# A change to a kernel

A Trainium2 kernel in raw Bass for eight cores. Each change is traced through the code before it is run; then its result is given, and at the end why.

## The inputs

From the reference program:

~~~python
kernel_name = 'mk_recurrent_d1_jaxref_1024_42da5b'
def setup_inputs(seed: int = 0):
    np.random.seed(seed)
    _w = jnp.asarray
    def _L0_attn_setup():
        import jax, jax.numpy as jnp
        import numpy as np
        DIM_IN, DIM_OUT, DIM_INNER = (1024, 1024, 512)
        key = jax.random.key(seed)
        k1, k2, k3, k4 = jax.random.split(key, 4)
        x = jax.random.normal(k1, (4, 2048, DIM_IN), dtype=jnp.float32)
        w_qkv = jax.random.uniform(k2, (DIM_INNER * 3, DIM_IN), dtype=jnp.float32, minval=-1.0, maxval=1.0) / np.sqrt(DIM_IN)
        w_out = jax.random.uniform(k3, (DIM_OUT, DIM_INNER), dtype=jnp.float32, minval=-1.0, maxval=1.0) / np.sqrt(DIM_INNER)
        b_out = jax.random.uniform(k4, (DIM_OUT,), dtype=jnp.float32, minval=-1.0, maxval=1.0) / np.sqrt(DIM_INNER)
        return {'x': x, 'w_qkv': w_qkv, 'w_out': w_out, 'b_out': b_out}
    _L0_attn_in = _L0_attn_setup()
    def _L0_ffn_setup():
        import jax, jax.numpy as jnp
        import numpy as np
        DIM = 1024
        HIDDEN = 3072
        SCALE = 1.0 / 127.0
        def _dequant(w_int, dtype):
            return w_int.astype(dtype) * jnp.asarray(SCALE, dtype)
        key = jax.random.key(seed)
        k_x, k_g, k_u, k_d = jax.random.split(key, 4)
        x = jax.random.normal(k_x, (4, 2048, DIM), dtype=jnp.float32)
        w_gate = jax.random.randint(k_g, (HIDDEN, DIM), -127, 128, dtype=jnp.int32)
        w_up = jax.random.randint(k_u, (HIDDEN, DIM), -127, 128, dtype=jnp.int32)
        w_down = jax.random.randint(k_d, (DIM, HIDDEN), -127, 128, dtype=jnp.int32)
        return {'x': x, 'w_gate': w_gate, 'w_up': w_up, 'w_down': w_down}
    _L0_ffn_in = _L0_ffn_setup()
    _d = {
        "L0_attn_x": _L0_attn_in["x"],
        "L0_attn_w_qkv": _L0_attn_in["w_qkv"],
        "L0_attn_w_out": _L0_attn_in["w_out"],
        "L0_attn_b_out": _L0_attn_in["b_out"],
        "L0_ffn_w_gate": _L0_ffn_in["w_gate"],
        "L0_ffn_w_up": _L0_ffn_in["w_up"],
        "L0_ffn_w_down": _L0_ffn_in["w_down"],
    }
    _x0 = _d["L0_attn_x"]
    _d["L0_attn_x"] = jax.random.normal(jax.random.fold_in(jax.random.key(seed), 1), (8, 2048, 1024), dtype=_x0.dtype)
    del _x0
    return _d
~~~

## The kernel

This version passes the check below. Parts that the changes do not touch are left out, as marked.

~~~python
import math
import contextlib
import numpy as np
import concourse.bass as bass
import concourse.mybir as mybir
import concourse.bass_utils as _bu
from concourse.bass_utils import run_bass_kernel_spmd
F32 = mybir.dt.float32
FP16 = mybir.dt.float16
I32 = mybir.dt.int32
AF = mybir.ActivationFunctionType
ALU = mybir.AluOpType
AX = mybir.AxisListType
T = 2048
D = 1024
DQ = 512
HID = 3072
NT = T // 128
KD = D // 128
KQ = DQ // 128
EPS = 1e-5
C_ATT = 1.0 / math.sqrt(DQ)
C127 = 1.0 / 127.0
C127SQ = 1.0 / (127.0 * 127.0)
NEG = -1.0e30
SA = 64.0
SP = 16.0
SG = 1.0 / 16.0
SD = 64.0
SH = 1.0 / 512.0
ENGINES = ("sy", "gp", "te", "ve", "se")
A11, A12, A22, S1, S2, S3, S4 = range(7)
LEFT = {1: A11, 2: A12, 3: S4, 4: A22, 5: S1, 6: S2, 7: S3}
B11, B12, B21, B22 = range(4)
T1, T2, T3, N4 = range(4)
RIGHT = {1: ("b", B11), 2: ("b", B21), 3: ("b", B22), 4: ("t", N4),
         5: ("t", T1), 6: ("t", T2), 7: ("t", T3)}
NTB = 4
NCELL = 6
CELL_STEPS = [("g", 1), ("g", 6), ("g", 5), ("u", 1), ("u", 6), ("u", 5), ("g", 2),
              ("g", 3), ("g", 7), ("u", 2), ("u", 3), ("u", 7), ("g", 4), ("u", 4)]
DOWN_STEPS = [1, 6, 5, 2, 7, 3, 4]
NSLOT = NCELL * len(CELL_STEPS) + NCELL * len(DOWN_STEPS)
NGRP = NSLOT // 2
RING = 11
class Queues:
    def __init__(self):
        self.ops = {e: [] for e in ENGINES}
        self.cnt = {}
        self.seen = {e: {} for e in ENGINES}
    def sem(self, name):
        self.cnt[name] = 0
    def wait(self, eng, *toks):
        for tok in toks:
            if tok is None:
                continue
            sem, val = tok
            assert 0 < val <= self.cnt[sem], (eng, tok, self.cnt[sem])
            if self.seen[eng].get(sem, 0) < val:
                self.seen[eng][sem] = val
                self.ops[eng].append(("w", sem, val))
    def op(self, eng, fn, inc=True):
        sem = {"te": "pe", "ve": "ve", "se": "se", "gp": "gp"}[eng]
        self.ops[eng].append(("c", fn, sem if inc else None, 1))
        if not inc:
            return None
        self.cnt[sem] += 1
        return (sem, self.cnt[sem])
    def dma(self, eng, out, in_, sem):
        self.ops[eng].append(("c", lambda e: e.dma_start(out=out, in_=in_), sem, 16))
        self.cnt[sem] += 16
        return (sem, self.cnt[sem])
    def tok(self, sem):
        return (sem, self.cnt[sem])
def build_program():
    nc = bass.Bass("TRN2", target_bir_lowering=False)
    x_d = nc.dram_tensor("x", [T, D], F32, kind="ExternalInput")
    wqkvT_d = nc.dram_tensor("wqkvT", [D, 3 * DQ], F32, kind="ExternalInput")
    woutT_d = nc.dram_tensor("woutT", [DQ, D], F32, kind="ExternalInput")
    brow_d = nc.dram_tensor("brow", [1, D], F32, kind="ExternalInput")
    wprep_d = nc.dram_tensor("wprep", [3 * NCELL, 128, 4, 1024], I32, kind="ExternalInput")
    ident_d = nc.dram_tensor("ident", [128, 128], F32, kind="ExternalInput")
    mask_d = nc.dram_tensor("mask", [128, 128], F32, kind="ExternalInput")
    out_d = nc.dram_tensor("out", [T, D], F32, kind="ExternalOutput")
    sscr_d = nc.dram_tensor("sscr", [T, D], F32)
    xs_d = nc.dram_tensor("xs_scr", [8, 128, 2, 7, 4, 128], FP16)
    wst_d = nc.dram_tensor("wst_scr", [128, NSLOT, 1024], FP16)
    off = [16896]
    def place(name, shape, dtype, at=None):
        nbytes = int(np.prod(shape[1:])) * mybir.dt.size(dtype)
        o = off[0] if at is None else at
        o = (o + 31) // 32 * 32
        t = nc.alloc_sbuf_tensor_at(name, list(shape), dtype, offset=o)
        off[0] = max(off[0], o + nbytes)
        assert off[0] <= 229200, (name, off[0])
        return t.ap()
    ident = place("identf", [128, 128], F32)
    maskt = place("maskt", [128, 128], F32)
    bbc_off = (off[0] + 31) // 32 * 32
    b_bc = place("b_bc", [128, D], F32)
    brow = place("brow_s", [1, D], F32, at=bbc_off)
    ones1 = place("ones1", [1, 128], F32)
    st12 = place("st12", [128, 2, 12], F32)
    mv = place("mv", [128, 2, 2], F32)
    stdv = place("stdv", [128, 2], F32)
    inv = place("inv", [128, 2], F32)
    negmi = place("negmi", [128, 2], F32)
    negmax = place("negmax", [128, 1], F32)
    negcm = place("negcm", [128, 1], F32)
    rsum = place("rsum", [128, 1], F32)
    invr = place("invr", [128, 1], F32)
    epsb = place("epsb", [128, 1], F32)
    base = (off[0] + 31) // 32 * 32
    def at(kb):
        return base + int(kb * 1024)
    xnT = (place("xnT_hi", [128, NT, KD, 128], FP16, at=at(0)),
           place("xnT_lo", [128, NT, KD, 128], FP16, at=at(32)))
    qT = (place("qT_hi", [128, KQ, T], FP16, at=at(64)), place("qT_lo", [128, KQ, T], FP16, at=at(80)))
    kT = (place("kT_hi", [128, KQ, T], FP16, at=at(96)), place("kT_lo", [128, KQ, T], FP16, at=at(112)))
    vtk = (place("v_hi", [128, NT, DQ], FP16, at=at(128)), place("v_lo", [128, NT, DQ], FP16, at=at(144)))
    sfp = place("s_fp", [128, 4, 512], F32, at=at(72))
    ssp = place("s_sp", [128, 2, 4, 512], FP16, at=at(88))
    wvf = place("wvf", [128, KD, DQ], F32, at=at(96))
    wvh = place("wvh", [128, KD, DQ], FP16, at=at(112))
    wvl = place("wvl", [128, KD, DQ], FP16, at=at(120))
    R3 = 160
    xt = place("xt", [128, 2, D], F32, at=at(R3))
    xnsc = place("xnsc", [128, 2, D], F32, at=at(R3 + 8))
    pfull = place("pfull", [128, T], F32, at=at(R3))
    pT = (place("pT_hi", [128, NT, 128], FP16, at=at(R3 + 8)),
          place("pT_lo", [128, NT, 128], FP16, at=at(R3 + 12)))
    wqf = place("wqf", [128, 2, KD, 128], F32, at=at(R3 + 16))
    wqh = place("wqh", [128, 2, KD, 128], FP16, at=at(R3 + 24))
    wql = place("wql", [128, 2, KD, 128], FP16, at=at(R3 + 28))
    wo = (place("wo_hi", [128, KQ, D], FP16, at=at(R3 + 16)),
          place("wo_lo", [128, KQ, D], FP16, at=at(R3 + 24)))
    oaT = (place("oaT_hi", [128, KQ, 128], FP16, at=at(R3 + 33)),
           place("oaT_lo", [128, KQ, 128], FP16, at=at(R3 + 34)))
    oaf = place("oaf", [128, DQ], F32, at=at(R3 + 35))
    stl = place("stl", [128, D], F32, at=at(R3 + 37))
    wof = [place("wof_st", [128, D], F32, at=at(R3 + 37)),
           place("wof_st2", [128, D], F32, at=at(R3 + 33))]
    sbf = place("sbf", [128, KD, 128], F32, at=at(R3 + 33))
    pb = [place(f"pb{i}", [128, 4, 1024], FP16, at=at(28 + 8 * i)) for i in range(2)]
    tbuf = [place(f"tb{i}", [128, 4, 1024], FP16, at=at(44 + 8 * i)) for i in range(2)]
    xs = place("xs", [128, 2, 2, 7, 4, 128], FP16, at=at(0))
    ring_at = [28 + 4 * i for i in range(9)] + [64, 68]
    ring = [place(f"ring{i}", [128, 2, 1024], FP16, at=at(ring_at[i])) for i in range(RING)]
    fh = place("fh", [128, 7, 512], F32, at=at(72))
    g_s1 = place("g_s1", [128, 512], F32, at=at(86))
    g_s15 = place("g_s15", [128, 512], F32, at=at(88))
    g_u2 = place("g_u2", [128, 512], F32, at=at(90))
    g_c11 = place("g_c11", [128, 512], F32, at=at(92))
    u_s1 = place("u_s1", [128, 512], F32, at=at(94))
    hA = (place("hA_hi", [128, 7, 12, 256], FP16, at=at(96)),
          place("hA_lo", [128, 7, 12, 256], FP16, at=at(138)))
    u_s15 = place("u_s15", [128, 512], F32, at=at(180))
    u_u2 = place("u_u2", [128, 512], F32, at=at(182))
    d_s1 = [place(f"d_s1{i}", [128, 512], F32, at=at(184 + 2 * i)) for i in range(2)]
    d_g = [place(f"d_g{i}", [128, 512], F32, at=at(188 + 2 * i)) for i in range(2)]
    sx = [place(f"sx{i}", [128, 2, 512], F32, at=at(192 + 4 * i)) for i in range(2)]
    d_u2 = [fh[:, 3], fh[:, 4]]
    d_s15 = [fh[:, 5], fh[:, 6]]
    ps = nc.alloc_psum_tensor("ps", [128, 4096], F32).ap()
    psA = ps[:, 0:2048]
    psB = ps[:, 2048:3072]
    psC = ps[:, 3072:4096]
    def bank(b):
        return ps[:, b * 512:(b + 1) * 512]
    k = Queues()
    sems = (["pe", "ve", "se", "gp", "dC", "dX0", "dX1", "dWq0", "dWq1", "dWv", "dWo", "dS",
             "dP0", "dP1", "dQ0", "dQ1", "dZ0", "dZ1", "dXS", "dL0", "dL1"]
            + [f"dO{i}" for i in range(8)]
            + [f"rg{i}" for i in range(RING)])
    for s in sems:
        k.sem(s)
    def copy(eng, out, in_, scale=None):
        if eng == "se":
            if scale is None:
                return k.op("se", lambda e: e.activation(out, in_, AF.Copy))
            return k.op("se", lambda e: e.activation(out, in_, AF.Copy, scale=scale))
        return k.op("ve", lambda e: e.tensor_copy(out, in_))
    def tt(out, a, b, op):
        return k.op("ve", lambda e: e.tensor_tensor(out, a, b, op))
    def stt(out, a, sc, b, op0, op1):
        return k.op("ve", lambda e: e.scalar_tensor_tensor(out, a, sc, b, op0, op1))
    def mm(out, lhsT, rhs, start, stop, inc=False, shared=False):
        return k.op("te", lambda e: e.matmul(out, lhsT, rhs, start=start, stop=stop,
                                             skip_group_check=shared), inc=inc)
    def mm_group(out, terms):
        n = len(terms)
        tok = None
        for j, (lhsT, rhs) in enumerate(terms):
            tok = mm(out, lhsT, rhs, j == 0, j == n - 1, inc=(j == n - 1))
        return tok
    def three(a, b):
        return [(a[0], b[0]), (a[0], b[1]), (a[1], b[0])]
    k.dma("sy", ident, ident_d.ap(), "dC")
    k.dma("sy", maskt, mask_d.ap(), "dC")
    t_const = k.dma("sy", brow, brow_d.ap(), "dC")
    k.op("ve", lambda e: e.memset(ones1, 1.0))
    t_ones = k.op("ve", lambda e: e.memset(epsb, EPS))
    k.wait("te", t_const, t_ones)
    for n in range(2):
        t_b = mm(psB[:, n * 512:(n + 1) * 512], ones1, brow[:, n * 512:(n + 1) * 512], True, True, inc=(n == 1))
    k.wait("ve", t_b)
    ve_bbc = copy("ve", b_bc, psB)
    x_r = x_d.ap().rearrange("(i p) d -> i p d", p=128)
    wq_r = wqkvT_d.ap().rearrange("(c p) e -> p c e", p=128)
    order = []
    for z in range(8):
# ... lines 212 to 225 left out
    def wq_load(mi):
        if mi >= 2:
            k.wait("sy", wsplit[mi - 2])
        wq_tok[mi] = k.dma("sy", wqf[:, mi % 2], wq_r[:, :, mi * 128:(mi + 1) * 128], f"dWq{mi % 2}")
    def w_split(mi):
        k.wait("ve", wq_tok[mi])
        if mi >= 2:
            k.wait("ve", wuse[mi - 2])
        t = k.op("ve", lambda e: e.tensor_scalar_mul(wqh[:, mi % 2], wqf[:, mi % 2], SA))
        k.wait("ve", t)
        wsplit[mi] = stt(wql[:, mi % 2], wqf[:, mi % 2], SA, wqh[:, mi % 2], ALU.mult, ALU.subtract)
    def wv_split(lo, hi):
        k.wait("ve", t_wv)
        t = k.op("ve", lambda e: e.tensor_scalar_mul(wvh[:, lo:hi], wvf[:, lo:hi], SA))
        k.wait("ve", t)
        return stt(wvl[:, lo:hi], wvf[:, lo:hi], SA, wvh[:, lo:hi], ALU.mult, ALU.subtract)
    def next_bank():
        b = qk_rr[0] % 4
        qk_rr[0] += 1
        k.wait("te", *qk_free.get(b, ()))
        return b
    def evac_split(b, src, dst_hi, dst_lo, before=()):
        k.wait("se", k.tok("pe"), *before)
        t = copy("se", dst_hi, src)
        k.wait("ve", t, *before)
        qk_free[b] = (tt(dst_lo, src, dst_hi, ALU.subtract),)
    def v_group(hh, tc, ready):
        k.wait("te", ready, t_wvs)
        b = next_bank()
        cols = slice(hh * 256, (hh + 1) * 256)
        terms = []
        for kc in range(KD):
            terms += three([xnT[0][:, tc, kc], xnT[1][:, tc, kc]], [wvh[:, kc, cols], wvl[:, kc, cols]])
        src = bank(b)[:, 0:256]
        mm_group(src, terms)
        evac_split(b, src, vtk[0][:, tc, cols], vtk[1][:, tc, cols])
    def qk_group(mi, n, ready, before=()):
        k.wait("te", ready, wsplit[mi])
        b = next_bank()
        terms = []
        for kc in range(KD):
            terms += three([wqh[:, mi % 2, kc], wql[:, mi % 2, kc]],
                           [xnT[0][:, 4 * n:4 * n + 4, kc], xnT[1][:, 4 * n:4 * n + 4, kc]])
        mm_group(bank(b), terms)
        dst = qT if mi < 4 else kT
        cols = slice(n * 512, (n + 1) * 512)
        evac_split(b, bank(b), dst[0][:, mi % 4, cols], dst[1][:, mi % 4, cols], before)
    wq_load(0)
    wq_load(1)
    def ln_chain(i):
# ... lines 276 to 288 left out
        t = k.op("ve", lambda e: e.tensor_scalar(negmi[:, p:p + 1], mv[:, p, 0:1], inv[:, p:p + 1], -1.0,
                                                 ALU.mult, ALU.mult))
# ... lines 291 to 295 left out
        if i + 2 < NT:
            k.wait("sy", se_ln[i])
            x_tok[i + 2] = k.dma("sy", xt[:, p], x_r[order[i + 2]], f"dX{p}")
    spill_tok = [None]
    def xn_evac_even(i):
        j = order[i]
        for half in range(2):
            cs = slice(4 * half, 4 * half + 4)
            src = psC[:, half * 512:(half + 1) * 512].rearrange("p (c n) -> p c n", c=4)
            k.wait("se", pe_tr_half[i][half])
            t = copy("se", xnT[0][:, j, cs], src)
            k.wait("ve", t)
            xn_evac[i] = tt(xnT[1][:, j, cs], src, xnT[0][:, j, cs], ALU.subtract)
    def xn_evac_odd(i):
# ... lines 310 to 320 left out
        lo, hi = psC[:, 0:512], psC[:, 512:1024]
# ... lines 322 to 327 left out
        t2 = tt(sfp[:, 1], sfp[:, 0], lo, ALU.subtract)
        k.wait("ve", t2)
        t4 = tt(sfp[:, 3], hi, sfp[:, 1], ALU.subtract)
        ps_free[i - 1] = t4
# ... lines 332 to 336 left out
        for hl in range(2):
            k.wait("gp", xn_evac[i - 1])
            k.dma("gp", xs_d.ap()[z, :, hl, 0:2], xnT[hl][:, z].rearrange("p (a c) n -> p a c n", a=2), f"dZ{z % 2}")
            k.wait("gp", xn_evac[i])
            k.dma("gp", xs_d.ap()[z, :, hl, 2], xnT[hl][:, j, 4:8], f"dZ{z % 2}")
            k.wait("gp", t_lo)
            spill_tok[0] = k.dma("gp", xs_d.ap()[z, :, hl, 3:7],
                                 ssp[:, hl].rearrange("p s (c n) -> p s c n", c=4), f"dZ{z % 2}")
# ... lines 345 to 350 left out
    for i in range(NT):
        k.wait("te", se_ln[i])
        pst = psC if i % 2 == 0 else psB
        if i == 1:
            k.wait("te", ve_bbc)
        if i >= 2:
            k.wait("te", ps_free[i - 2], xn_evac[i - 2])
        halves = []
        for half in range(2):
# ... lines 360 to 391 left out
    for mi in range(2, 8):
# ... lines 393 to 397 left out
        if mi + 2 < 8:
            wq_load(mi + 2)
    p1_done = (k.tok("ve"), k.tok("se"))
    pe_qkv = k.tok("pe")
    k.wait("gp", k.tok("dZ0"), k.tok("dZ1"), pe_qkv)
    for pr in range(2):
        xs_tok = k.dma("gp", xs[:, pr], xs_d.ap()[pr], "dXS")
    NUNIT = 3 * NCELL
    st_tok = [None] * NUNIT
    ld_tok = [None] * NUNIT
    def prep_load(u):
        if u >= 2:
            k.wait("gp", st_tok[u - 2])
        ld_tok[u] = k.dma("gp", pb[u % 2], wprep_d.ap()[u], f"dP{u % 2}")
    def prep_slot(u, pr):
        kind, c = u // NCELL, u % NCELL
        if kind == 2:
            return NCELL * len(CELL_STEPS) + NCELL * DOWN_STEPS.index(pr) + c
        return len(CELL_STEPS) * c + CELL_STEPS.index(("gu"[kind], pr))
    def prep_unit(u):
        b, t_ = pb[u % 2], tbuf[u % 2]
        k.wait("ve", ld_tok[u])
        if u >= 2:
            k.wait("ve", st_tok[u - 2])
        a1 = tt(t_[:, T1], b[:, B12], b[:, B11], ALU.subtract)
        tt(t_[:, T3], b[:, B22], b[:, B12], ALU.subtract)
        k.wait("ve", a1)
        a2 = tt(t_[:, T2], b[:, B22], t_[:, T1], ALU.subtract)
        k.wait("ve", a2)
        a4 = tt(t_[:, N4], b[:, B21], t_[:, T2], ALU.subtract)
        k.wait("sy", ld_tok[u], a4)
        for pr in range(1, 8):
            where, j = RIGHT[pr]
            src = (b if where == "b" else t_)[:, j]
            st_tok[u] = k.dma("sy", wst_d.ap()[:, prep_slot(u, pr)], src, f"dQ{u % 2}")
        if u + 2 < NUNIT:
            prep_load(u + 2)
    prep_load(0)
    prep_load(1)
    se_exp = [None] * NT
    ptr_done = [None] * NT
    pe_sc = [None] * NT
    tr_free = [p1_done, p1_done, None]
    stl_done = None
    stl_b4 = None
    tile_order = []
    for z in range(NT // 2):
        tile_order += [z, NT - 1 - z]
    pos = {g: z for z, g in enumerate(tile_order)}
    def nxt(i):
        return tile_order[pos[i] + 1] if pos[i] + 1 < NT else None
    def prv(i):
        return tile_order[pos[i] - 1] if pos[i] else None
    def scores(i):
        ncols = (i + 1) * 128
        if prv(i) is None:
            k.wait("te", *p1_done)
        else:
            k.wait("te", se_exp[prv(i)])
        qi = slice(i * 128, (i + 1) * 128)
        for b in range((ncols + 511) // 512):
            nb = min(512, ncols - b * 512)
            kj = slice(b * 512, b * 512 + nb)
            terms = []
            for kc in range(KQ):
                terms += three([qT[0][:, kc, qi], qT[1][:, kc, qi]], [kT[0][:, kc, kj], kT[1][:, kc, kj]])
            pe_sc[i] = mm_group(psA[:, b * 512:b * 512 + nb], terms)
    def softprep(j):
        ncols = (j + 1) * 128
        dg = psA[:, j * 128:(j + 1) * 128]
        k.wait("ve", pe_sc[j])
        t = tt(dg, dg, maskt, ALU.add)
        k.wait("ve", t)
        if prv(j) is not None:
            k.wait("ve", se_exp[prv(j)])
        t = k.op("ve", lambda e: e.reduce_max(negmax, psA[:, 0:ncols], axis=AX.X, negate=True))
        k.wait("ve", t)
        t = k.op("ve", lambda e: e.tensor_scalar_mul(negcm, negmax, C_ATT / (SA * SA)))
        k.wait("se", t)
        if prv(j) is not None:
            k.wait("se", ptr_done[prv(j)], invr_tok[0])
        se_exp[j] = k.op("se", lambda e: e.activation(pfull[:, 0:ncols], psA[:, 0:ncols], AF.Exp, bias=negcm,
                                                      scale=C_ATT / (SA * SA), accum_out=rsum))
    invr_tok = [None]
    scores(tile_order[0])
    softprep(tile_order[0])
    wo_r = woutT_d.ap().rearrange("(c p) o -> p c o", p=128)
    wo_lo = [None] * KQ
    for hw in range(KQ):
        if hw >= 2:
            k.wait("se", wo_lo[hw - 2])
        t = k.dma("se", wof[hw % 2], wo_r[:, hw], "dWo")
        k.wait("se", t, wsplit[7], wuse[7])
        t2 = copy("se", wo[0][:, hw], wof[hw % 2], scale=SD)
        k.wait("ve", t, t2)
        wo_lo[hw] = stt(wo[1][:, hw], wof[hw % 2], SD, wo[0][:, hw], ALU.mult, ALU.subtract)
    s_tok = None
    unit = 0
    extra = {1, 3, 5, 7}
    ring_tok = [None] * (NTB * NGRP)
    ring_use = [None] * (NTB * NGRP)
    def ring_load(n):
        if n >= NTB * NGRP:
            return
        gi = n % NGRP
        if n >= RING:
            k.wait("sy", ring_use[n - RING])
        elif n >= 9:
            k.wait("sy", k.tok("pe"))
        if n < RING:
            k.wait("sy", st_tok[NUNIT - 1], st_tok[NUNIT - 2])
        ring_tok[n] = k.dma("sy", ring[n % RING], wst_d.ap()[:, 2 * gi:2 * gi + 2], f"rg{n % RING}")
    for i in tile_order:
        k.wait("ve", se_exp[i], stl_done)
        t = k.op("ve", lambda e: e.reciprocal(invr, rsum))
        k.wait("ve", t)
        invr_tok[0] = k.op("ve", lambda e: e.tensor_scalar_mul(invr, invr, 1.0 / (SA * SP * SG * SD)))
        if nxt(i) is not None:
            scores(nxt(i))
        k.wait("te", se_exp[i])
        pT_ready = []
        slots = [psC[:, 0:512], psC[:, 512:1024], psB[:, 512:1024]]
        for g in range((i + 4) // 4):
            sl = g % 3
            if tr_free[sl] is not None:
                k.wait("te", *tr_free[sl])
            if sl == 2:
                k.wait("te", stl_done)
            jmax = min(4, i + 1 - g * 4)
            for j4 in range(jmax):
                j = g * 4 + j4
                o = slots[sl][:, j4 * 128:(j4 + 1) * 128]
                i_ = pfull[:, j * 128:(j + 1) * 128]
                t = k.op("te", lambda e, o=o, i_=i_: e.transpose(o, i_, ident), inc=(j4 == jmax - 1))
            src = slots[sl].rearrange("p (c n) -> p c n", c=4)[:, 0:jmax]
            gs = slice(g * 4, g * 4 + jmax)
            k.wait("se", t)
            t2 = copy("se", pT[0][:, gs], src, scale=SP)
            k.wait("ve", t2)
            done = stt(pT[1][:, gs], src, SP, pT[0][:, gs], ALU.mult, ALU.subtract)
            tr_free[sl] = (done,)
            pT_ready.append(done)
        ptr_done[i] = t
        k.wait("te", stl_b4)
        nmm = (i + 1) * 3
        m = 0
        for j in range(i + 1):
            if j % 4 == 0:
                k.wait("te", pT_ready[j // 4])
            for (pa, va) in three([pT[0][:, j], pT[1][:, j]], [vtk[0][:, j], vtk[1][:, j]]):
                t = mm(psB[:, 0:512], pa, va, m == 0, m == nmm - 1, inc=(m == nmm - 1))
                m += 1
        k.wait("se", t)
        t = copy("se", oaf, psB[:, 0:512])
        k.wait("te", t)
        oa_evac = []
        for mq in range(KQ):
            sl = mq % 3
            if tr_free[sl] is not None:
                k.wait("te", *tr_free[sl])
            o = slots[sl][:, 0:128]
            i_ = oaf[:, mq * 128:(mq + 1) * 128]
            t = k.op("te", lambda e, o=o, i_=i_: e.transpose(o, i_, ident))
            k.wait("se", t)
            t2 = copy("se", oaT[0][:, mq], o, scale=SG)
            k.wait("ve", t2)
            done = stt(oaT[1][:, mq], o, SG, oaT[0][:, mq], ALU.mult, ALU.subtract)
            tr_free[sl] = (done,)
            oa_evac.append(done)
        if nxt(i) is not None:
            softprep(nxt(i))
        k.wait("te", wo_lo[KQ - 1])
        for n2 in range(2):
            cols = slice(n2 * 512, (n2 + 1) * 512)
            for kc in range(KQ):
                k.wait("te", oa_evac[kc] if n2 == 0 else oa_evac[2])
                for q, (oa, wa) in enumerate(three([oaT[0][:, kc], oaT[1][:, kc]],
                                                   [wo[0][:, kc, cols], wo[1][:, kc, cols]])):
                    t = mm(psB[:, cols], oa, wa, kc == 0 and q == 0, kc == KQ - 1 and q == 2,
                           inc=(kc == KQ - 1 and q == 2))
        k.wait("ve", t, s_tok)
        stl_b4 = stt(stl[:, 0:512], psB[:, 0:512], invr, b_bc[:, 0:512], ALU.mult, ALU.add)
        stl_done = stt(stl[:, 512:1024], psB[:, 512:1024], invr, b_bc[:, 512:1024], ALU.mult, ALU.add)
        k.wait("sy", stl_done)
        s_tok = k.dma("sy", sscr_d.ap()[i * 128:(i + 1) * 128], stl, "dS")
        z = pos[i]
        for _ in range(2 if z in extra else 1):
            if unit < NUNIT:
                prep_unit(unit)
                unit += 1
        if z == NT - 2:
            assert unit == NUNIT
            for n in range(9):
                ring_load(n)
    ring_load(9)
    ring_load(10)
    free = {0: k.tok("se"), 1: k.tok("se"), 2: k.tok("se"), 3: k.tok("se"), 4: stl_done, 5: stl_done,
            6: tr_free[0][0], 7: tr_free[1][0]}
    se_att = k.tok("se")
    ve_att = k.tok("ve")
    pe_att = k.tok("pe")
    k.wait("se", pe_att, ve_att)
    k.wait("ve", pe_att, se_att)
    GB = {"g": (0, 1, 2), "u": (3, 4, 5)}
    DB = {1: (6, 7), 2: (6, 7), 6: (1, 4), 7: (1, 4), 4: (1, 4), 5: (2, 5), 3: (2, 5)}
    slot_no = [0]
    d_busy = {}
    h_ready = {}
    pe_down = None
    se_u2g = None
    def product(tb, kind, pr):
        b = GB[kind][{1: 0, 2: 0, 6: 1, 7: 1, 4: 1, 5: 2, 3: 2}[pr]]
        n, s = divmod(slot_no[0], 2)
        slot_no[0] += 1
        k.wait("te", ring_tok[n], xs_tok, free[b])
        c = LEFT[pr]
        for hp in range(2):
            o = bank(b)[:, hp * 256:(hp + 1) * 256]
            for kc in range(4):
                w = ring[n % RING][:, s, hp * 512 + kc * 128: hp * 512 + (kc + 1) * 128]
                for hl in range(2):
                    fin = hp == 1 and kc == 3 and hl == 1
                    t = mm(o, w, xs[:, :, hl, c, kc], pr in (1, 6, 5) and hp == 0 and kc == 0 and hl == 0,
                           fin, inc=fin, shared=True)
        if s == 1:
            ring_use[n] = t
            ring_load(n + RING)
        return t
    def tail_ops(c, tk):
        t_s1 = [None]
        def s12():
            k.wait("ve", tk["h21"], *d_busy.get("f34", ()))
            t = tt(fh[:, S1], u_s1, fh[:, A22], ALU.add)
            k.wait("ve", t, tk["h11"])
            t_s1[0] = tt(fh[:, S2], fh[:, S1], fh[:, A11], ALU.subtract)
        def s34():
            k.wait("ve", *d_busy.get("f56", ()))
            tk["s3"] = tt(fh[:, S3], fh[:, A11], u_s1, ALU.subtract)
            k.wait("ve", t_s1[0], tk["h12"])
            tk["s4"] = tt(fh[:, S4], fh[:, A12], fh[:, S2], ALU.subtract)
        def dst(hl, lo, hi):
            return hA[hl][:, lo:hi, 2 * c:2 * c + 2].rearrange("p s a n -> p s (a n)")
        def hi_a():
            k.wait("se", pe_down, tk["h22"], tk["h11"], tk["h12"])
            tk["ha"] = copy("se", dst(0, 0, 3), fh[:, 0:3])
        def hi_s():
            k.wait("se", tk["s4"])
            tk["hs"] = copy("se", dst(0, 3, 7), fh[:, 3:7])
        def lo_a():
            k.wait("ve", tk["ha"])
            tk["la"] = h_ready[(c, "a")] = tt(dst(1, 0, 3), fh[:, 0:3], dst(0, 0, 3), ALU.subtract)
        def lo_s():
            k.wait("ve", tk["hs"])
            h_ready[(c, "s")] = tt(dst(1, 3, 7), fh[:, 3:7], dst(0, 3, 7), ALU.subtract)
        return {0: [s12], 1: [s34, hi_a], 2: [lo_a, hi_s], 3: [lo_s]}
    def silu(out, in_, scale):
        return k.op("se", lambda e: e.activation(out, in_, AF.Silu, scale=scale))
    def cell(tb, c, tail, prev):
        tk = {}
        for idx, (kind, pr) in enumerate(CELL_STEPS):
# ... lines 658 to 688 left out
            else:
# ... lines 690 to 695 left out
                elif pr == 5:
                    k.wait("ve", t, tk["s1u"])
                    free[5] = tk["s15u"] = tt(u_s15, g, u_s1, ALU.add)
                elif pr == 2:
                    k.wait("ve", t, tk["sg11"], prev.get("ha"), prev.get("la"))
                    free[3] = tk["h11"] = stt(fh[:, A11], a, SH, g_c11, ALU.mult, ALU.mult)
                elif pr == 3:
                    k.wait("ve", t, tk["u2u"])
                    free[5] = x = tt(fh[:, A12], g, u_u2, ALU.add)
                    k.wait("ve", x, tk["sg12"])
                    tk["h12"] = stt(fh[:, A12], fh[:, A12], SH, g_u2, ALU.mult, ALU.mult)
                elif pr == 7:
                    k.wait("ve", t, tk["s15u"])
                    free[4] = x = tt(fh[:, A22], b, u_s15, ALU.add)
                    k.wait("ve", x, tk["sg22"])
                    tk["h22"] = stt(fh[:, A22], fh[:, A22], SH, g_s15, ALU.mult, ALU.mult)
                else:
                    k.wait("ve", t)
                    free[4] = x = tt(u_s1, b, u_s1, ALU.add)
                    k.wait("ve", x, tk["sg21"])
                    tk["h21"] = stt(u_s1, u_s1, SH, g_c11, ALU.mult, ALU.mult)
            for fn in tail.get(idx, ()):
                fn()
        return tk
    x_q = x_d.ap().rearrange("(i p) (b n) -> i b p n", p=128, b=2)
    s_q = sscr_d.ap().rearrange("(i p) (b n) -> i b p n", p=128, b=2)
    o_q = out_d.ap().rearrange("(i p) (b n) -> i b p n", p=128, b=2)
    blk_no = [0]
    sx_tok = {}
    sx_use = {}
    o_tok = {}
    all_blk = []
    for tb in range(NTB):
        for (ha, hb) in ((0, 0), (1, 1), (0, 1), (1, 0)):
            for j in range(2):
                all_blk.append((2 * tb + j + 8 * ha, hb))
    def sx_load(n):
        if n >= len(all_blk):
            return
        ti, hb = all_blk[n]
        if n >= 2:
            k.wait("gp", sx_use[n - 2])
        k.wait("gp", s_all)
        k.dma("gp", sx[n % 2][:, 0], s_q[ti, hb], f"dL{n % 2}")
        sx_tok[n] = k.dma("gp", sx[n % 2][:, 1], x_q[ti, hb], f"dL{n % 2}")
    s_all = k.tok("dS")
    sx_load(0)
    sx_load(1)
    def finish_block(buf, t_g):
        n = blk_no[0]
        blk_no[0] += 1
        ti, hb = all_blk[n]
        k.wait("ve", t_g, sx_tok[n])
        t = tt(buf, buf, sx[n % 2][:, 0], ALU.mult)
        k.wait("ve", t)
        sx_use[n] = t = tt(buf, buf, sx[n % 2][:, 1], ALU.add)
        k.wait("gp", t)
        o_tok[n] = k.dma("gp", o_q[ti, hb], buf, f"dO{n % 8}")
        sx_load(n + 2)
        return o_tok[n]
    SC = C127SQ / SH
    def down(tb, tail):
        nonlocal pe_down
        tk = {}
        for idx, pr in enumerate(DOWN_STEPS):
            banks = DB[pr]
            fresh = pr in (1, 6, 5)
            c = LEFT[pr]
            for u in range(NCELL):
                n, s = divmod(slot_no[0], 2)
                slot_no[0] += 1
                k.wait("te", ring_tok[n], free[banks[0]], free[banks[1]],
                       h_ready[(u, "a" if c < 3 else "s")])
                for hp in range(2):
                    w = ring[n % RING][:, s, hp * 512:(hp + 1) * 512]
                    for j in range(2):
                        for hl in range(2):
                            first = fresh and u == 0 and hp == 0 and hl == 0
                            fin = u == NCELL - 1 and hp == 1 and hl == 1
                            last = j == 1 and hl == 1 and hp == 1
                            t = mm(bank(banks[j]), hA[hl][:, c, 2 * u + hp, j * 128:(j + 1) * 128], w,
                                   first, fin, inc=last, shared=True)
                if s == 1:
                    ring_use[n] = t
                    ring_load(n + RING)
                if idx == 0 and u in tail:
                    for fn in tail[u]:
# ... lines 783 to 812 left out
    for tb in range(NTB):
# ... lines 814 to 819 left out
        if tb + 1 < NTB:
            k.wait("gp", pe_cells)
            for pr in range(2):
                t_xs = k.dma("gp", xs[:, pr], xs_d.ap()[2 * (tb + 1) + pr], "dXS")
# ... lines 824 to 826 left out
    for s in sems:
        if s.startswith("d") or s.startswith("rg"):
            k.wait("sy", k.tok(s))
    with contextlib.ExitStack() as stack:
        sem_objs = {s: stack.enter_context(nc.semaphore(s)) for s in k.cnt}
        block = stack.enter_context(nc.Block())
        def body(eng_name):
            def run(eng):
                for item in k.ops[eng_name]:
                    if item[0] == "w":
                        eng.wait_ge(sem_objs[item[1]], item[2])
                    else:
                        _, fn, inc, amt = item
                        ins = fn(eng)
                        if inc is not None:
                            ins.then_inc(sem_objs[inc], amt)
            return run
        block.sync(body("sy"))
        block.gpsimd(body("gp"))
        block.tensor(body("te"))
# ... lines 847 to 849 left out
_PROG_CACHE = {}
def _lay_gu(w):
    a = w.T.reshape(2, 4, 128, 2, NCELL, 2, 128)
    a = a.transpose(4, 2, 0, 3, 5, 1, 6)
    return a.reshape(NCELL, 128, 4, 1024)
def _lay_d(w):
    a = w.T.reshape(2, NCELL, 2, 128, 2, 512)
    a = a.transpose(1, 3, 0, 4, 2, 5)
    return a.reshape(NCELL, 128, 4, 1024)
# ... lines 859 to 868 left out
    ident = np.eye(128, dtype=np.float32)
# ... lines 870 to 884 left out
~~~

## The check

Each version is built for the chip and then run in the instruction-level simulator with its race detector on. The run must end, and the outputs must be finite and agree with the reference within bounds. A version can fail by a data race, a semaphore race, a deadlock, NaN or inf, wrong values, a read of memory that it has not written, or a refusal by the build. The simulator fills memory that was never written with NaN and refuses most reads of bytes that still belong to an earlier tile.

## Change 1, to the kernel above

~~~diff
--- before.py
+++ after.py
@@ -107,8 +107,8 @@
     negmi = place("negmi", [128, 2], F32)
     negmax = place("negmax", [128, 1], F32)
     negcm = place("negcm", [128, 1], F32)
-    rsum = place("rsum", [128, 1], F32)
-    invr = place("invr", [128, 1], F32)
+    rsum = place("rsum", [128, 2], F32)
+    invr = place("invr", [128, 2], F32)
     epsb = place("epsb", [128, 1], F32)
     base = (off[0] + 31) // 32 * 32
     def at(kb):
@@ -134,10 +134,9 @@
     wql = place("wql", [128, 2, KD, 128], FP16, at=at(R3 + 28))
     wo = (place("wo_hi", [128, KQ, D], FP16, at=at(R3 + 16)),
           place("wo_lo", [128, KQ, D], FP16, at=at(R3 + 24)))
-    oaT = (place("oaT_hi", [128, KQ, 128], FP16, at=at(R3 + 33)),
-           place("oaT_lo", [128, KQ, 128], FP16, at=at(R3 + 34)))
-    oaf = place("oaf", [128, DQ], F32, at=at(R3 + 35))
-    stl = place("stl", [128, D], F32, at=at(R3 + 37))
+    oaT = [(place(f"oaT_hi{i}", [128, KQ, 128], FP16, at=at(R3 + 33 + 2 * i)),
+            place(f"oaT_lo{i}", [128, KQ, 128], FP16, at=at(R3 + 34 + 2 * i))) for i in range(2)]
+    stl = [place("stl0", [128, D], F32, at=at(R3 + 37)), place("stl1", [128, D], F32, at=at(60))]
     wof = [place("wof_st", [128, D], F32, at=at(R3 + 37)),
            place("wof_st2", [128, D], F32, at=at(R3 + 33))]
     sbf = place("sbf", [128, KD, 128], F32, at=at(R3 + 33))
@@ -168,7 +167,7 @@
     def bank(b):
         return ps[:, b * 512:(b + 1) * 512]
     k = Queues()
-    sems = (["pe", "ve", "se", "gp", "dC", "dX0", "dX1", "dWq0", "dWq1", "dWv", "dWo", "dS",
+    sems = (["pe", "ve", "se", "gp", "dC", "dX0", "dX1", "dWq0", "dWq1", "dWv", "dWo", "dS0", "dS1",
              "dP0", "dP1", "dQ0", "dQ1", "dZ0", "dZ1", "dXS", "dL0", "dL1"]
             + [f"dO{i}" for i in range(8)]
             + [f"rg{i}" for i in range(RING)])
@@ -435,52 +434,55 @@
     prep_load(0)
     prep_load(1)
     se_exp = [None] * NT
+    pe_sc = [None] * NT
+    ve_mask = [None] * NT
     ptr_done = [None] * NT
-    pe_sc = [None] * NT
-    tr_free = [p1_done, p1_done, None]
-    stl_done = None
-    stl_b4 = None
-    tile_order = []
-    for z in range(NT // 2):
-        tile_order += [z, NT - 1 - z]
-    pos = {g: z for z, g in enumerate(tile_order)}
-    def nxt(i):
-        return tile_order[pos[i] + 1] if pos[i] + 1 < NT else None
-    def prv(i):
-        return tile_order[pos[i] - 1] if pos[i] else None
+    inv_ok = [None] * NT
+    oa_ok = [None] * NT
+    sc_free = {b: p1_done for b in range(4)}
+    tr_free = {4: p1_done, 5: p1_done}
+    av_free = p1_done
+    out_free = p1_done
+    stl_sent = [None, None]
+    def sc_base(i):
+        return 1024 if i < 8 and i % 2 else 0
     def scores(i):
+        qi = slice(i * 128, (i + 1) * 128)
         ncols = (i + 1) * 128
-        if prv(i) is None:
-            k.wait("te", *p1_done)
-        else:
-            k.wait("te", se_exp[prv(i)])
-        qi = slice(i * 128, (i + 1) * 128)
         for b in range((ncols + 511) // 512):
             nb = min(512, ncols - b * 512)
             kj = slice(b * 512, b * 512 + nb)
+            lo = sc_base(i) + b * 512
+            k.wait("te", *sc_free[lo // 512])
             terms = []
             for kc in range(KQ):
                 terms += three([qT[0][:, kc, qi], qT[1][:, kc, qi]], [kT[0][:, kc, kj], kT[1][:, kc, kj]])
-            pe_sc[i] = mm_group(psA[:, b * 512:b * 512 + nb], terms)
-    def softprep(j):
-        ncols = (j + 1) * 128
-        dg = psA[:, j * 128:(j + 1) * 128]
-        k.wait("ve", pe_sc[j])
-        t = tt(dg, dg, maskt, ALU.add)
-        k.wait("ve", t)
-        if prv(j) is not None:
-            k.wait("ve", se_exp[prv(j)])
-        t = k.op("ve", lambda e: e.reduce_max(negmax, psA[:, 0:ncols], axis=AX.X, negate=True))
+            pe_sc[i] = mm_group(ps[:, lo:lo + nb], terms)
+    def sc_mask(i):
+        lo = sc_base(i) + i * 128
+        dg = ps[:, lo:lo + 128]
+        k.wait("ve", pe_sc[i])
+        ve_mask[i] = tt(dg, dg, maskt, ALU.add)
+    def softmax(i):
+        row = ps[:, sc_base(i):sc_base(i) + (i + 1) * 128]
+        k.wait("ve", ve_mask[i])
+        if i:
+            k.wait("ve", se_exp[i - 1])
+        t = k.op("ve", lambda e: e.reduce_max(negmax, row, axis=AX.X, negate=True))
         k.wait("ve", t)
         t = k.op("ve", lambda e: e.tensor_scalar_mul(negcm, negmax, C_ATT / (SA * SA)))
         k.wait("se", t)
-        if prv(j) is not None:
-            k.wait("se", ptr_done[prv(j)], invr_tok[0])
-        se_exp[j] = k.op("se", lambda e: e.activation(pfull[:, 0:ncols], psA[:, 0:ncols], AF.Exp, bias=negcm,
-                                                      scale=C_ATT / (SA * SA), accum_out=rsum))
-    invr_tok = [None]
-    scores(tile_order[0])
-    softprep(tile_order[0])
+        if i:
+            k.wait("se", ptr_done[i - 1])
+        if i >= 2:
+            k.wait("se", inv_ok[i - 2])
+        se_exp[i] = k.op("se", lambda e: e.activation(pfull[:, 0:(i + 1) * 128], row, AF.Exp, bias=negcm,
+                                                      scale=C_ATT / (SA * SA), accum_out=rsum[:, i % 2:i % 2 + 1]))
+        for b in range((i + 4) // 4):
+            sc_free[sc_base(i) // 512 + b] = (se_exp[i],)
+    scores(0)
+    sc_mask(0)
+    softmax(0)
     wo_r = woutT_d.ap().rearrange("(c p) o -> p c o", p=128)
     wo_lo = [None] * KQ
     for hw in range(KQ):
@@ -491,108 +493,110 @@
         t2 = copy("se", wo[0][:, hw], wof[hw % 2], scale=SD)
         k.wait("ve", t, t2)
         wo_lo[hw] = stt(wo[1][:, hw], wof[hw % 2], SD, wo[0][:, hw], ALU.mult, ALU.subtract)
-    s_tok = None
-    unit = 0
-    extra = {1, 3, 5, 7}
     ring_tok = [None] * (NTB * NGRP)
     ring_use = [None] * (NTB * NGRP)
+    RING_A = 8
     def ring_load(n):
         if n >= NTB * NGRP:
             return
         gi = n % NGRP
         if n >= RING:
             k.wait("sy", ring_use[n - RING])
-        elif n >= 9:
-            k.wait("sy", k.tok("pe"))
+        elif n >= RING_A:
+            k.wait("sy", k.tok("pe"), *stl_sent)
         if n < RING:
             k.wait("sy", st_tok[NUNIT - 1], st_tok[NUNIT - 2])
         ring_tok[n] = k.dma("sy", ring[n % RING], wst_d.ap()[:, 2 * gi:2 * gi + 2], f"rg{n % RING}")
-    for i in tile_order:
-        k.wait("ve", se_exp[i], stl_done)
-        t = k.op("ve", lambda e: e.reciprocal(invr, rsum))
-        k.wait("ve", t)
-        invr_tok[0] = k.op("ve", lambda e: e.tensor_scalar_mul(invr, invr, 1.0 / (SA * SP * SG * SD)))
-        if nxt(i) is not None:
-            scores(nxt(i))
-        k.wait("te", se_exp[i])
-        pT_ready = []
-        slots = [psC[:, 0:512], psC[:, 512:1024], psB[:, 512:1024]]
-        for g in range((i + 4) // 4):
-            sl = g % 3
-            if tr_free[sl] is not None:
-                k.wait("te", *tr_free[sl])
-            if sl == 2:
-                k.wait("te", stl_done)
-            jmax = min(4, i + 1 - g * 4)
-            for j4 in range(jmax):
-                j = g * 4 + j4
-                o = slots[sl][:, j4 * 128:(j4 + 1) * 128]
-                i_ = pfull[:, j * 128:(j + 1) * 128]
-                t = k.op("te", lambda e, o=o, i_=i_: e.transpose(o, i_, ident), inc=(j4 == jmax - 1))
-            src = slots[sl].rearrange("p (c n) -> p c n", c=4)[:, 0:jmax]
-            gs = slice(g * 4, g * 4 + jmax)
-            k.wait("se", t)
-            t2 = copy("se", pT[0][:, gs], src, scale=SP)
-            k.wait("ve", t2)
-            done = stt(pT[1][:, gs], src, SP, pT[0][:, gs], ALU.mult, ALU.subtract)
-            tr_free[sl] = (done,)
-            pT_ready.append(done)
+    def turn(i, g, ready):
+        b = 4 + g % 2
+        k.wait("te", se_exp[i], *tr_free[b])
+        jmax = min(4, i + 1 - g * 4)
+        for j4 in range(jmax):
+            j = g * 4 + j4
+            o = bank(b)[:, j4 * 128:(j4 + 1) * 128]
+            i_ = pfull[:, j * 128:(j + 1) * 128]
+            t = k.op("te", lambda e, o=o, i_=i_: e.transpose(o, i_, ident), inc=(j4 == jmax - 1))
         ptr_done[i] = t
-        k.wait("te", stl_b4)
-        nmm = (i + 1) * 3
-        m = 0
+        src = bank(b).rearrange("p (c n) -> p c n", c=4)[:, 0:jmax]
+        gs = slice(g * 4, g * 4 + jmax)
+        k.wait("se", t)
+        t2 = copy("se", pT[0][:, gs], src, scale=SP)
+        k.wait("ve", t2)
+        done = stt(pT[1][:, gs], src, SP, pT[0][:, gs], ALU.mult, ALU.subtract)
+        tr_free[b] = (done,)
+        ready.append(done)
+    def values(i, ready):
+        nonlocal av_free
+        k.wait("te", *av_free)
         for j in range(i + 1):
             if j % 4 == 0:
-                k.wait("te", pT_ready[j // 4])
-            for (pa, va) in three([pT[0][:, j], pT[1][:, j]], [vtk[0][:, j], vtk[1][:, j]]):
-                t = mm(psB[:, 0:512], pa, va, m == 0, m == nmm - 1, inc=(m == nmm - 1))
-                m += 1
-        k.wait("se", t)
-        t = copy("se", oaf, psB[:, 0:512])
-        k.wait("te", t)
-        oa_evac = []
-        for mq in range(KQ):
-            sl = mq % 3
-            if tr_free[sl] is not None:
-                k.wait("te", *tr_free[sl])
-            o = slots[sl][:, 0:128]
-            i_ = oaf[:, mq * 128:(mq + 1) * 128]
-            t = k.op("te", lambda e, o=o, i_=i_: e.transpose(o, i_, ident))
-            k.wait("se", t)
-            t2 = copy("se", oaT[0][:, mq], o, scale=SG)
-            k.wait("ve", t2)
-            done = stt(oaT[1][:, mq], o, SG, oaT[0][:, mq], ALU.mult, ALU.subtract)
-            tr_free[sl] = (done,)
-            oa_evac.append(done)
-        if nxt(i) is not None:
-            softprep(nxt(i))
-        k.wait("te", wo_lo[KQ - 1])
-        for n2 in range(2):
-            cols = slice(n2 * 512, (n2 + 1) * 512)
-            for kc in range(KQ):
-                k.wait("te", oa_evac[kc] if n2 == 0 else oa_evac[2])
-                for q, (oa, wa) in enumerate(three([oaT[0][:, kc], oaT[1][:, kc]],
-                                                   [wo[0][:, kc, cols], wo[1][:, kc, cols]])):
-                    t = mm(psB[:, cols], oa, wa, kc == 0 and q == 0, kc == KQ - 1 and q == 2,
-                           inc=(kc == KQ - 1 and q == 2))
-        k.wait("ve", t, s_tok)
-        stl_b4 = stt(stl[:, 0:512], psB[:, 0:512], invr, b_bc[:, 0:512], ALU.mult, ALU.add)
-        stl_done = stt(stl[:, 512:1024], psB[:, 512:1024], invr, b_bc[:, 512:1024], ALU.mult, ALU.add)
-        k.wait("sy", stl_done)
-        s_tok = k.dma("sy", sscr_d.ap()[i * 128:(i + 1) * 128], stl, "dS")
-        z = pos[i]
-        for _ in range(2 if z in extra else 1):
-            if unit < NUNIT:
-                prep_unit(unit)
-                unit += 1
-        if z == NT - 2:
+                k.wait("te", ready[j // 4])
+            for m in range(KQ):
+                o = bank(6)[:, m * 128:(m + 1) * 128]
+                ds = slice(m * 128, (m + 1) * 128)
+                for q, (va, pa) in enumerate(three([vtk[0][:, j, ds], vtk[1][:, j, ds]],
+                                                   [pT[0][:, j], pT[1][:, j]])):
+                    fin = j == i and q == 2
+                    t = mm(o, va, pa, j == 0 and m == 0 and q == 0, fin, inc=fin and m == KQ - 1, shared=True)
+        hi, lo = oaT[i % 2]
+        hi, lo = (x.rearrange("p c n -> p (c n)") for x in (hi, lo))
+        k.wait("se", t, wo_lo[KQ - 1])
+        t = copy("se", hi, bank(6), scale=SG)
+        k.wait("ve", t)
+        oa_ok[i] = stt(lo, bank(6), SG, hi, ALU.mult, ALU.subtract)
+        av_free = (oa_ok[i],)
+    def project(i, n2):
+        nonlocal out_free
+        cols = slice(n2 * 512, (n2 + 1) * 512)
+        oa = oaT[i % 2]
+        k.wait("te", oa_ok[i], *out_free)
+        terms = []
+        for kc in range(KQ):
+            terms += three([oa[0][:, kc], oa[1][:, kc]], [wo[0][:, kc, cols], wo[1][:, kc, cols]])
+        t = mm_group(bank(7), terms)
+        k.wait("ve", t, inv_ok[i], stl_sent[i % 2])
+        t = stt(stl[i % 2][:, cols], bank(7), invr[:, i % 2:i % 2 + 1], b_bc[:, cols], ALU.mult, ALU.add)
+        out_free = (t,)
+        if n2 == 1:
+            k.wait("sy", t)
+            stl_sent[i % 2] = k.dma("sy", sscr_d.ap()[i * 128:(i + 1) * 128], stl[i % 2], f"dS{i % 2}")
+    extra = {10, 11, 12, 13}
+    unit = 0
+    for i in range(NT):
+        if i + 1 < NT:
+            scores(i + 1)
+            sc_mask(i + 1)
+        ready = []
+        ngr = (i + 4) // 4
+        for g in range(min(2, ngr)):
+            turn(i, g, ready)
+        if i:
+            project(i - 1, 0)
+        for g in range(2, ngr):
+            turn(i, g, ready)
+        iv = invr[:, i % 2:i % 2 + 1]
+        k.wait("ve", se_exp[i])
+        t = k.op("ve", lambda e, iv=iv: e.reciprocal(iv, rsum[:, i % 2:i % 2 + 1]))
+        k.wait("ve", t)
+        inv_ok[i] = k.op("ve", lambda e, iv=iv: e.tensor_scalar_mul(iv, iv, 1.0 / (SA * SP * SG * SD)))
+        if i + 1 < NT:
+            softmax(i + 1)
+        values(i, ready)
+        if i:
+            project(i - 1, 1)
+        for _ in range(0 if i == 0 or i == 15 else 2 if i in extra else 1):
+            prep_unit(unit)
+            unit += 1
+        if i == NT - 2:
             assert unit == NUNIT
-            for n in range(9):
+            for n in range(RING_A):
                 ring_load(n)
-    ring_load(9)
-    ring_load(10)
-    free = {0: k.tok("se"), 1: k.tok("se"), 2: k.tok("se"), 3: k.tok("se"), 4: stl_done, 5: stl_done,
-            6: tr_free[0][0], 7: tr_free[1][0]}
+    project(NT - 1, 0)
+    project(NT - 1, 1)
+    for n in range(RING_A, RING):
+        ring_load(n)
+    free = {0: sc_free[0][0], 1: sc_free[1][0], 2: sc_free[2][0], 3: sc_free[3][0], 4: tr_free[4][0],
+            5: tr_free[5][0], 6: av_free[0], 7: out_free[0]}
     se_att = k.tok("se")
     ve_att = k.tok("ve")
     pe_att = k.tok("pe")
@@ -735,10 +739,10 @@
         ti, hb = all_blk[n]
         if n >= 2:
             k.wait("gp", sx_use[n - 2])
-        k.wait("gp", s_all)
+        k.wait("gp", *s_all)
         k.dma("gp", sx[n % 2][:, 0], s_q[ti, hb], f"dL{n % 2}")
         sx_tok[n] = k.dma("gp", sx[n % 2][:, 1], x_q[ti, hb], f"dL{n % 2}")
-    s_all = k.tok("dS")
+    s_all = (k.tok("dS0"), k.tok("dS1"))
     sx_load(0)
     sx_load(1)
     def finish_block(buf, t_g):
~~~

### Trace

1. The diff, in order.
- `rsum` and `invr` grow from `[128, 1]` to `[128, 2]`.
- `oaT` becomes two pairs at 193 to 197 KiB, `oaf` goes, and `stl` becomes `stl0` at 197 KiB and `stl1` at 60 KiB.
- Semaphore `dS` becomes `dS0`, `dS1`.
- Scores use bank base 0 or 1024 with `sc_free`. Mask and softmax are split, tiles run 0 to 15, and `rsum` is indexed by `i % 2`.
- `RING_A = 8` replaces 9, and late loads wait for `stl_sent`.
- `turn` uses banks 4 and 5, `values` bank 6, `project` bank 7. The loop is pipelined by one tile.
- `free` and `s_all` follow the new names.

2. Small tiles. `rsum` is now 8 bytes per partition, and `place` rounds each start to 32, so `epsb` and `base` do not move. No space sum is needed.

3. `stl1` covers 60 to 64 KiB. `tbuf[1]` ends at 60 and `qT_hi` starts at 64. `xnT_lo` (32 to 64) holds tokens 14 and 15 there. Could a spill DMA still be reading them? `stl1` is first written by `project(1, 0)` in trip 2. Trip 1 ran `prep_unit(0)`, where VectorE waits for `ld_tok[0]`. That load was issued by gp after `k.wait("gp", k.tok("dZ0"), k.tok("dZ1"), pe_qkv)`. The question closes there.

4. `oaT` (193 to 197) shares bytes with `wof_st2`, and `stl0` with `wof_st`. `values` has `k.wait("se", t, wo_lo[KQ - 1])` before the first `oaT` write, and `wo_lo[3]` follows every read of both staging tiles. The `stl0` write waits for a matmul that waited for `oa_ok`. Later `sx` loads over the region wait for both members of `s_all`.

5. Ring. Loads 0 to 7 occupy 28 to 60 KiB, clear of `stl1`. They wait for the last two `st_tok`. Load 8 is at 60 KiB, 9 and 10 over `qT`; they wait for `k.tok("pe"), *stl_sent` after `project(15, 1)`. Units: trips 1 to 14 give 14, plus four extras, 18 = `NUNIT`, so the assertion at trip 14 holds.

6. Score banks. Even tiles up to 6 use banks 0 and 1 (at most 896 columns), odd tiles up to 7 use banks 2 and 3 (at most 1024). Tile 8 needs 1152 columns, banks 0 to 2; bank 2 waits for `se_exp[7]`, queued in trip 6. Tile 15 uses all four after `se_exp[14]`. The mask waits for `pe_sc[i]`, and exp follows mask and maximum through `negcm`. No bank is shared in flight.

7. Bank 6 holds four column regions in one group set. Only `j == 0 and m == 0 and q == 0` has `start`. The Trainium skill's PSUM page states that such a matmul clears the bits of the whole bank on the quadrants written, so the first write into regions 1 to 3 overwrites and later ones add. Operands `[key, d]` and `[key, query]` give `[d, query]`, which is the layout `project` needs. The single evacuation starts after the last increment, and `av_free` guards the next tile.

8. Reuse on `oaT`, `pT` and `pfull`. The `oaT` write of tile i waits for `values(i)` on TensorE, issued after `project(i - 2, 1)`. `pT` of tile i+1 is written after its transposes, issued after `values(i)`. `pfull` waits for `ptr_done[i - 1]`. Matmuls complete in program order, so these waits suffice.

9. `invr` lost the wait on `stl_done`. Slot `i % 2` was last read by `project(i - 2, 1)`. Before the reciprocal of tile i, `project(i - 1, 0)` makes TensorE wait for `out_free` and VectorE wait for TensorE, so that read is complete. Both `stl` slots are guarded by `stl_sent[i % 2]`, with one DMA in flight per semaphore.

10. Deadlock. In trip i SE runs the turn copies, then exp(i+1), which needs `ptr_done[i]` and `inv_ok[i - 1]`, both queued ahead, then the value copy. TensorE's scores(i+1) need at most `se_exp[i]`, queued in the previous trip. No cycle appears.

11. Closures. `k.op` only stores the function; it is called in `body` as `ins = fn(eng)`, after every Python loop has ended. `softmax` is a function, so its `i` is fixed per call. The main loop's line is different: `lambda e, iv=iv: e.reciprocal(iv, rsum[:, i % 2:i % 2 + 1])`. It binds `iv` but not `i`. That `i` is the `build_program` variable, read at emission.

12. What is `i` at emission? After `for i in range(NT)` it is 15. The printed later loops use `tb`, `ha`, `hb`, `j`, `pr`, `s`; comprehensions and nested function parameters do not rebind it. Lines 814 to 819 and 824 to 826 are left out and could rebind it, though nothing printed suggests so. With 15, all sixteen reciprocals read `rsum[:, 1:2]`, while `iv` was bound correctly.

13. Trip 0 by hand. `se_exp[0]` writes `rsum[:, 0:1]`. The reciprocal waits for `se_exp[0]` and reads `rsum[:, 1:2]`. The first writer of column 1 is `se_exp[1]`, queued behind `negcm` of softmax(1), itself after this reciprocal on VectorE. Nothing printed wrote those four bytes earlier: they were padding after the old `rsum`. The fill is NaN, so `invr[:, 0]` becomes NaN, its scaling too, and `project(0, ...)` spreads it into `stl0` and output rows 0 to 127.

14. Middle and last trips. Tile 2 reads the sum of tile 1, finite but wrong; odd tiles read their own. Is there a race on column 1? `se_exp[3]` waits for `negcm` of tile 3, later on VectorE than reciprocal(2), so the order holds. Were `i` rebound to an even value, the odd tiles would have wrong sums instead.

15. Weighing. Buffers, banks, rings and semaphores close. The late-bound `i` is met on every schedule at tile 0, before any wrong finite value matters. The cause is an unwritten column and its visible form is a NaN from the reciprocal; naming it as an unwritten read is the close second. The forecast is NaN on the way to the output.

Verdict before the run: it produces NaN or inf (chance of passing: 3 in 100).

### Result

The version read memory that it had not written, or went out of bounds.

~~~text
RuntimeError: Attempt to read data for sbuf tensor rsum_55 (id: 18) accessed memory that's uninitialized
~~~

## Trying a fix

Steps 11 to 13 found this fault. The message's `rsum_55` is the tensor `rsum`, whose column 1 the reciprocal of tile 0 reads through the late-bound `i`, 15 at emission, before `se_exp[1]` fills it; the simulator stops at that read, ahead of any NaN in `invr`.

~~~diff
--- before.py
+++ after.py
@@ -577,5 +577,6 @@
         iv = invr[:, i % 2:i % 2 + 1]
         k.wait("ve", se_exp[i])
-        t = k.op("ve", lambda e, iv=iv: e.reciprocal(iv, rsum[:, i % 2:i % 2 + 1]))
+        rs = rsum[:, i % 2:i % 2 + 1]
+        t = k.op("ve", lambda e, iv=iv, rs=rs: e.reciprocal(iv, rs))
         k.wait("ve", t)
         inv_ok[i] = k.op("ve", lambda e, iv=iv: e.tensor_scalar_mul(iv, iv, 1.0 / (SA * SP * SG * SD)))
~~~

The slice of `rsum` is now taken while tile `i` is being traced and bound as a default, so each reciprocal reads the column that `se_exp[i]` wrote. The other deferred functions of the change bind their operands or take them from a call's own frame. No count, wait or byte moves. The remaining risk is a second fault hidden behind the early stop, such as a race over `stl1`, `oaT` or the handover of the banks to the later phase. Chance of passing: 82 in 100.

The patched version passed the check.

The pass confirms that each reciprocal now reads the column its own tile filled, and in the simulator no second fault shows behind the first; the patched version was not run on a chip. The patch cures the fault and gives up nothing: both columns and the overlap stay, with no added wait. The cause's "15 at emission" rests on left-out lines: the message fits any odd value, and 15 is only likely.

## Why change 1 failed

The rule is Python's late binding: a lambda looks up a free name when it is called, and a default argument is evaluated when the lambda is made. `ins = fn(eng)` makes the call after all the loops. The passing kernel before the change had a single `rsum`, with no index to bind.

A chip would likely be harmed too (not run): tile 0 would use leftover bytes, and tiles 2, 4 up to 14 would be divided by the previous odd tile's sum.

The trace in hindsight. The cause was reached: steps 11 to 13 decided it.

The symptom was put one stage too late. Step 13, "`invr[:, 0]` becomes NaN", and step 15, "its visible form is a NaN from the reciprocal", are false for this run: the simulator refused the read, so no NaN was reported. Step 15 had the right form as "the close second".

The numbers recount correctly, among them 18 units, 896, 1024 and 1152 columns, and `stl1` at 60 to 64 KiB. Step 12 rested partly on left-out lines that might rebind `i`, and said so. Its list of the printed later loops leaves out `n`, of `for n in range(RING_A, RING)`, which does not rebind `i` either. The pass of the patched version supports the closures of steps 3 to 10 in the simulator, and settles nothing about the chip.

To carry over. When a change adds a loop-indexed slice inside a lambda that is stored and called after the loop, check that every name in it that is rebound before that call, the index included, is bound as a default or by a function call. Then work out which slot the final index value selects and whether that slot is written before the first read.
